# A change to a kernel

A Trainium2 kernel in Tile for eight cores. Each change is traced through the code before it is run; then its result is given, and at the end why.

## The inputs

From the reference program:

~~~python
kernel_name = 'mk_decoder_postln_d1_seqx_r8_27a9ef'
~~~

The reference program's inputs, by name, type and shape, before any split over the cores:

~~~text
x: bfloat16 [32, 128, 128]
ctx_1024: bfloat16 [32, 128, 128]
L0_attn_W_in: bfloat16 [512, 128]
L0_attn_conv_w: bfloat16 [256, 1, 4]
L0_attn_conv_b: bfloat16 [256]
L0_attn_W_x: bfloat16 [96, 256]
L0_attn_W_dt: bfloat16 [256, 64]
L0_attn_b_dt: bfloat16 [256]
L0_attn_A_log: bfloat16 [256, 16]
L0_attn_D_skip: bfloat16 [256]
L0_attn_W_out: bfloat16 [128, 256]
L0_xattn_W_Q: bfloat16 [128, 128]
L0_xattn_W_K: bfloat16 [128, 128]
L0_xattn_W_V: bfloat16 [128, 128]
L0_xattn_W_O: bfloat16 [128, 128]
L0_ffn_w_red: bfloat16 [128, 16]
L0_ffn_wg: bfloat16 [8, 16]
L0_ffn_w1: bfloat16 [8, 128, 512]
L0_ffn_b1: bfloat16 [8, 512]
L0_ffn_w2: bfloat16 [8, 512, 128]
L0_ffn_b2: bfloat16 [8, 128]
~~~

## The kernel

This version passes the check below. Parts that the changes do not touch are left out, as marked.

~~~python
from concourse import bass, mybir
from concourse.kernels.custom_comms.mesh import tile_mesh_allgather_device
from concourse.kernels.custom_comms.operand import get_peer_info
from concourse.libnrt import PhysicalAddress, logical_to_physical_core_id
F32 = mybir.dt.float32
F32R = mybir.dt.float32r
BF = mybir.dt.bfloat16
F16 = mybir.dt.float16
AF = mybir.ActivationFunctionType
OP = mybir.AluOpType
AX = mybir.AxisListType
GROUPS = [list(range(8))]
ALL = ("core_a", "core_b", "hbm")
BIG = float(2 ** 29)
LNEXP = "natural_log_exp_and_others"
def input_shard_spec():
    return {
        "x": (ALL, None, None),
        "ctx_1024": (ALL, None, None),
        "L0_attn_W_dt": (ALL, None),
        "L0_attn_b_dt": (ALL,),
        "L0_attn_A_log": (ALL, None),
        "L0_attn_D_skip": (ALL,),
    }
def kernel(tc, ins, outs):
    nc = tc.nc
    out = outs[0]
    V, S, G, T, SY = nc.vector, nc.scalar, nc.gpsimd, nc.tensor, nc.sync
    def after(a, b):
        tc.add_manual_dep(a.ins, b.ins.name,
                          mybir.DependencyInfo(mybir.DependencyClass.NoSync, mybir.DependencyReason.DATA),
                          reason="order")
    with tc.sbuf_pool(name="sb", bufs=1) as sb:
        def tl(name, shape, dt=F32):
            return sb.tile(shape, dt, name=name)
        pre = S.preload_act_table_set(LNEXP)
        def load(name, shape, src, eng=SY):
            t = tl(name, shape, BF)
            eng.dma_start(out=t[:], in_=src)
            return t
        wd = load("wd", [32, 64], ins["L0_attn_W_dt"][:, :])
        wx = load("wx", [96, 256], ins["L0_attn_W_x"][:, :])
        bdt = tl("bdt", [32, 2], BF)
        V.memset(bdt[:], 0.0)
        SY.dma_start(out=bdt[:, 0:1], in_=ins["L0_attn_b_dt"][:].unsqueeze(1))
        al = load("al", [4, 128], ins["L0_attn_A_log"][:, :].rearrange("(g a) n -> g (a n)", g=4))
        xin = load("xin", [128, 4, 128], ins["x"][:, :, :].rearrange("b t d -> t b d"))
        wz = load("wz", [128, 2, 128], ins["L0_attn_W_in"][256:512, :].rearrange("(c e) d -> e c d", c=2))
        cin = load("cin", [128, 4, 128], ins["ctx_1024"][:, :, :].rearrange("b t d -> t b d"))
        wqkvo = tl("wqkvo", [128, 4, 128], BF)
        for i, n in enumerate("KVQO"):
            SY.dma_start(out=wqkvo[:, i, :], in_=ins["L0_xattn_W_" + n][:, :])
        dsk = load("dsk", [1, 32], ins["L0_attn_D_skip"][:].unsqueeze(0))
        wo_m = load("wo_m", [128, 256], ins["L0_attn_W_out"][:, :])
        wg = load("wg", [8, 16], ins["L0_ffn_wg"][:, :])
        wred = load("wred", [128, 16], ins["L0_ffn_w_red"][:, :])
        rep = tl("rep", [32, 32, 16], BF)
        V.memset(rep[:], 1.0)
        G.affine_select(out=rep[:], in_=rep[:], compare_op=OP.is_equal, fill=0.0, base=0,
                        pattern=[[-1, 32], [0, 16]], channel_multiplier=1)
        rep = rep[:].rearrange("e a n -> e (a n)")
        idb = tl("idb", [128, 128], BF)
        V.memset(idb[:], 1.0)
        G.affine_select(out=idb[:], in_=idb[:], compare_op=OP.is_equal, fill=0.0, base=0,
                        pattern=[[-1, 128]], channel_multiplier=1)
        mask = tl("mask", [128, 4, 32])
        V.memset(mask[:], 1.0)
        G.affine_select(out=mask[:], in_=mask[:], compare_op=OP.is_ge, fill=0.0, base=0,
                        pattern=[[128, 4], [-16, 32]], channel_multiplier=1)
        G.affine_select(out=mask[:], in_=mask[:], compare_op=OP.is_ge, fill=0.0, base=15,
                        pattern=[[-128, 4], [16, 32]], channel_multiplier=-1)
# ... lines 72 to 77 left out
        eps = tl("eps", [128, 1])
        V.memset(eps[:], 1e-5)
        avg = tl("avg", [128, 128], BF)
        V.memset(avg[:], 1.0 / 128)
        sel = tl("sel", [96, 2, 128])
        V.memset(sel[:], 1.0)
        G.affine_select(out=sel[:].rearrange("r c (a n) -> r c a n", a=8), in_=sel[:].rearrange("r c (a n) -> r c a n", a=8),
                        compare_op=OP.is_equal, fill=0.0, base=-64,
                        pattern=[[-16, 2], [0, 8], [-1, 16]], channel_multiplier=1)
        hm = tl("hm", [128, 8])
        G.memset(hm[:], 1.0)
        G.affine_select(out=hm[:], in_=hm[:], compare_op=OP.is_ge, fill=0.0, base=0,
                        pattern=[[-16, 8]], channel_multiplier=1)
        G.affine_select(out=hm[:], in_=hm[:], compare_op=OP.is_ge, fill=0.0, base=15,
                        pattern=[[16, 8]], channel_multiplier=-1)
        tri = tl("tri", [128, 128])
        G.memset(tri[:], 1.0)
        G.affine_select(out=tri[:], in_=tri[:], compare_op=OP.is_ge, fill=0.0, base=0,
                        pattern=[[1, 128]], channel_multiplier=-1)
        pm_cm = tc.psum_pool(name="pm", bufs=1)
        pm = pm_cm.__enter__()
        TAG = dict(pwd="a", pt="v", pal="c", px="c", pwz="c", pu="a", pq="v", pct="c", pk="c", pwo="a", pv="v", py="c", pbc="c", prt="v", ps20="c", ps21="c", fil2="a", psc="c", pxs0="a", pxs1="v", ph10="c", ph11="c", pyT="a", ptr="a", pyb="v", poa="c", pob="c",
                   p10="a", p11="v", pvq0="c", pvq1="c", psum="a", pvar="v", pcx="c", pg="a", pxt="c", pr="v")
        def bank(name, shape, dt=F32):
            tag = TAG[name]
            return pm.tile(shape, dt, name=name, tag=tag, bufs=2 if tag == "c" else 1)
        def bank2(name, shape, dt=F32):
            return pm.tile(shape, dt, name=name, tag="d", bufs=2)
        EN = mybir.EngineType
        tc_cm = tc.manual_schedule(engines={EN.PE, EN.DVE, EN.Activation, EN.Pool})
        tc_cm.__enter__()
        dl = tl("dl", [64, 2], BF)
        dlf = tl("dlf", [96, 1])
# ... lines 111 to 117 left out
        SY.dma_start(out=b2[0:8, :], in_=ins["L0_ffn_b2"][:, :])
        pwd = bank("pwd", [64, 512])
        T.matmul(pwd[:], wd[:], rep, start=True, stop=True)
        wdt = tl("wdt", [64, 512], BF)
        S.copy(wdt[:], pwd[:])
        V.tensor_reduce(out=dlf[:], in_=wx[:], axis=AX.X, op=OP.add)
        V.tensor_copy(out=dl[:, 0:1], in_=dlf[0:64, :])
        V.tensor_tensor(out=dl[:, 1:2], in0=dlf[0:64, :], in1=dl[:, 0:1], op=OP.subtract)
        cen = tl("cen", [128, 128], BF)
        V.tensor_scalar(out=cen[:], in0=idb[:], scalar1=-1.0 / 128, scalar2=None, op0=OP.add)
        nid = tl("nid", [128, 128], BF)
        V.tensor_scalar(out=nid[:], in0=idb[:], scalar1=-1.0, scalar2=None, op0=OP.mult)
        id16 = tl("id16", [128, 128], F16)
        V.tensor_copy(out=id16[:], in_=idb[:])
        idf = tl("idf", [128, 128])
        G.tensor_copy(out=idf[:], in_=idb[:])
        pt = bank("pt", [128, 5, 2])
        for g in range(4):
            T.matmul(pt[:, g, :], rep[:, 128 * g:128 * g + 128], bdt[:], start=(g == 0), stop=False,
                     skip_group_check=True)
        for c in range(2):
            T.matmul(pt[:, 4, c:c + 1], sel[:, c, :], dlf[:], start=False, stop=True, skip_group_check=True)
        for g in range(4):
            T.matmul(pt[:, g, :], wdt[:, 128 * g:128 * g + 128], dl[:], start=False, stop=True, skip_group_check=True)
        pal = bank("pal", [128, 4], BF)
        T.transpose(pal[:], al[:], idb[0:4, 0:4])
        ea = tl("ea", [128, 4])
        S.activation(ea[:], pal[:], AF.Exp)
        t4 = tl("t4", [128, 4])
        V.tensor_reduce(out=t4[:], in_=pt[:, 0:4, :], axis=AX.X, op=OP.add)
        tm = tl("tm", [128, 4])
        V.tensor_scalar(out=tm[:], in0=t4[:], scalar1=30.0, scalar2=None, op0=OP.min)
        bc = tl("bc", [128, 2])
        V.tensor_copy(out=bc[:], in_=pt[:, 4, :])
        nea = tl("nea", [128, 4])
        V.tensor_scalar(out=nea[:], in0=ea[:], scalar1=1e30, scalar2=-1.0, op0=OP.min, op1=OP.mult)
        ex = tl("ex", [128, 4])
        S.activation(ex[:], tm[:], AF.Exp)
        l1 = tl("l1", [128, 4])
        S.activation(l1[:], ex[:], AF.Ln, bias=1.0)
        de = tl("de", [128, 4])
        V.tensor_tensor(out=de[:], in0=t4[:], in1=l1[:], op=OP.max)
        aa = tl("aa", [128, 4])
        V.tensor_tensor(out=aa[:], in0=nea[:], in1=de[:], op=OP.mult)
# ... lines 162 to 165 left out
        V.tensor_tensor(out=bcp[:], in0=bc[:, 0:1], in1=bc[:, 1:2], op=OP.mult)
        px = bank("px", [128, 512], BF)
# ... lines 168 to 170 left out
        V.tensor_scalar(out=wv_[:], in0=de[:], scalar1=bcp[:], scalar2=None, op0=OP.mult)
        lw = tl("lw", [128, 4, 32])
        V.tensor_tensor(out=lw[:], in0=mask[:], in1=wv_[:].unsqueeze(2).to_broadcast([128, 4, 32]), op=OP.mult)
        lwh = tl("lwh", [128, 4, 32], BF)
        V.tensor_copy(out=lwh[:], in_=lw[:])
        lwl = tl("lwl", [128, 4, 32], BF)
        V.tensor_tensor(out=lwl[:], in0=lw[:], in1=lwh[:], op=OP.subtract)
        pwz = bank("pwz", [128, 2, 128], BF)
        for c in range(2):
            T.transpose(pwz[:, c, :], wz[:, c, :], idb[:])
        xT = tl("xT", [128, 512], BF)
        V.tensor_copy(out=xT[:], in_=px[:])
        wf = bank2("wf", [128, 2, 512])
        def warm(n):
            for k in range(n):
                T.matmul(wf[:, k % 2, 0:128], avg[:], idb[:], start=True, stop=True)
        warm(2)
        pu = bank("pu", [128, 32])
# ... lines 189 to 193 left out
        umine = tl("umine", [128, 32])
        V.tensor_copy(out=umine[:], in_=pu[:])
        wzT = tl("wzT", [128, 2, 128], BF)
        V.tensor_copy(out=wzT[:], in_=pwz[:])
        pct = bank2("pct", [128, 2, 1024], BF)
# ... lines 199 to 213 left out
        G.affine_select(out=lin[:], in_=lin[:], compare_op=OP.is_ge, fill=0.0, base=0,
                        pattern=[[1, 8], [-1, 8]], channel_multiplier=0)
        trs = tl("trs", [128, 128], BF)
        G.memset(trs[:], 1.0)
        G.affine_select(out=trs[:], in_=trs[:], compare_op=OP.is_ge, fill=0.0, base=-1,
                        pattern=[[1, 128]], channel_multiplier=-1)
# ... lines 220 to 229 left out
        vpad = tl("vpad", [128, 4, 8, 128], F16)
        G.memset(vpad[:].bitcast(F32), 0.0)
        ohs = idb[:, 0:8].unsqueeze(2).to_broadcast([128, 8, 64])
        wgf = tl("wgf", [8, 16])
        G.tensor_copy(out=wgf[:], in_=wg[:])
        wsq = tl("wsq", [8, 16])
        G.tensor_tensor(out=wsq[:], in0=wgf[:], in1=wgf[:], op=OP.mult)
        wredf = tl("wredf", [128, 16])
        G.tensor_copy(out=wredf[:], in_=wred[:])
        pz = bank2("pz", [128, 2, 512])
# ... lines 240 to 243 left out
        pq = bank("pq", [128, 3, 128], BF)
        for i in range(3):
            T.transpose(pq[:, i, :], wqkvo[:, i, :], idb[:])
        wqT = tl("wqT", [128, 128], F32R)
# ... lines 248 to 250 left out
        V.tensor_copy(out=cT[:], in_=pct[:, 0, 0:512])
        V.tensor_copy(out=wkT[:], in_=pq[:, 0, :])
        V.tensor_copy(out=wvT[:], in_=pq[:, 1, :])
        pwo = bank("pwo", [128, 3, 128])
# ... lines 255 to 258 left out
        V.tensor_copy(out=woc[:], in_=pwo[:])
        V.tensor_scalar(out=wqT[:], in0=pq[:, 2, :], scalar1=0.25, scalar2=None, op0=OP.mult)
        pkv = bank2("pkv", [128, 2, 512])
        pk = pkv[:, 0, :]
        T.matmul(pk, wkT[:], cT[:], start=True, stop=True)
        kT = tl("kT", [128, 512], F16)
# ... lines 265 to 267 left out
        pv = pkv[:, 1, :].rearrange("p (b h d) -> p b h d", b=4, h=8)
        py = bank("py", [128, 2, 128])
# ... lines 270 to 280 left out
        kpad = tl("kpad", [128, 8, 512], F16)
        def vcopy():
            S.copy(vd, pv)
        def kp(E, h):
            E.tensor_scalar(out=kpad[:, h, :], in0=kT[:], scalar1=hm[:, h:h + 1], scalar2=None, op0=OP.mult)
        kp(G, 7)
        kp(G, 6)
        io16 = tl("io16", [128, 960], F16)
# ... lines 289 to 295 left out
        qT = tl("qT", [128, 512], F16)
# ... lines 297 to 303 left out
        c1r, lnv, rs, sqs, pvq = ([None] * 2 for _ in range(5))
        def sqr(h):
            sqs[h] = tl("sq%d" % h, [128, 256], BF)
            S.activation(sqs[h][:], p1s[h][:], AF.Square)
        def c1c(h):
            c1r[h] = tl("c1r%d" % h, [128, 256], F32R)
            V.tensor_copy(out=c1r[h][:], in_=p1s[h][:])
        def var(h):
            pvq[h] = bank("pvq%d" % h, [128, 2, 256])
            T.matmul(pvq[h][:, 0, :], avg[:], sqs[h][:], start=True, stop=True)
        def qpr(h):
            T.matmul(pvq[h][:, 1, :], wqT[:], c1r[h][:], start=True, stop=True)
        def rstd(h):
            lnv[h] = tl("lnv%d" % h, [128, 256])
            S.activation(lnv[h][:], pvq[h][:, 0, :], AF.Ln, bias=eps[:])
            rs[h] = tl("rs%d" % h, [128, 256])
            S.activation(rs[h][:], lnv[h][:], AF.Exp, scale=-0.5)
        def qx(h):
            hs = slice(256 * h, 256 * h + 256)
            V.tensor_tensor(out=qT[:, hs], in0=pvq[h][:, 1, :], in1=rs[h][:], op=OP.mult)
        p1c = tl("p1c", [128, 512])
        def pcp(h):
            S.copy(p1c[:, 256 * h:256 * h + 256], p1s[h][:])
        def xx(h):
            hs = slice(256 * h, 256 * h + 256)
            G.tensor_tensor(out=x1[:, hs], in0=p1c[:, hs], in1=rs[h][:], op=OP.mult)
        kp(V, 0)
        kp(V, 1)
        sqr(0)
        c1c(0)
        var(0)
        qpr(0)
        kp(V, 2)
        sqr(1)
        c1c(1)
        rstd(0)
        var(1)
        qpr(1)
        kp(V, 3)
        vcopy()
        kp(V, 4)
        kp(V, 5)
        qx(0)
        rstd(1)
# ... lines 348 to 351 left out
        gm = tl("gm", [128, 8])
        wss = tl("wss", [8, 1])
        V.tensor_reduce(out=wss[:], in_=wsq[:], axis=AX.X, op=OP.add)
        wn = tl("wn", [8, 1])
        V.tensor_scalar(out=wn[:], in0=wss[:], scalar1=1e-8, scalar2=None, op0=OP.max)
        wl = tl("wl", [8, 1])
        S.activation(wl[:], wn[:], AF.Ln)
        wr = tl("wr", [8, 1])
        S.activation(wr[:], wl[:], AF.Exp, scale=-0.5)
        wgn = tl("wgn", [8, 16])
        wgT = tl("wgT", [16, 8])
        wrT = tl("wrT", [16, 128])
        def gate1():
            V.tensor_scalar(out=wgn[:], in0=wgf[:], scalar1=wr[:], scalar2=None, op0=OP.mult)
        def gate2():
            prt = bank("prt", [128, 2, 128])
            T.transpose(prt[0:16, 0, 0:8], wgn[:], idf[0:8, 0:8])
            T.transpose(prt[0:16, 1, 0:128], wredf[:], idf[:])
            V.tensor_copy(out=wgT[:], in_=prt[0:16, 0, 0:8])
            V.tensor_copy(out=wrT[:], in_=prt[0:16, 1, 0:128])
            return prt
        def gate3(prt):
            T.matmul(prt[:, 0, 8:16], wrT[:], wgT[:], start=True, stop=True)
        def gate4(prt):
            V.tensor_copy(out=gm[:], in_=prt[:, 0, 8:16])
# ... lines 377 to 384 left out
        ps, ee, at, cx, p2, m1, ls, ri, lnv2, rs2, sq2 = ([None] * 4 for _ in range(11))
        with tc.sbuf_pool(name="sa", bufs=4) as sa:
            def st(name, shape, dt=F32):
                return sa.tile(shape, dt, name=name)
            def bsl(b):
                return slice(128 * b, 128 * b + 128)
            def halves(b):
                return [ps[b][0][:], ps[b][1][:]] if b == 2 else [ps[b][:, 0:4, :], ps[b][:, 4:8, :]]
            def SC(b):
                if b == 2:
                    ps[b] = [bank("ps2%d" % j, [128, 4, 128]) for j in range(2)]
                else:
                    ps[b] = bank2("ps", [128, 8, 128])
                for h in range(8):
                    T.matmul(halves(b)[h // 4][:, h % 4, :], kpad[:, h, bsl(b)], qT[:, bsl(b)], start=(h % 4 == 0),
                             stop=False, skip_group_check=True)
            def MX(b):
                m1[b] = st("m1", [128, 1, 128], BF)
                if b == 2:
                    m2 = st("m2", [128, 2, 128], BF)
                    for j in range(2):
                        V.tensor_reduce(out=m2[:, j, :], in_=ps[b][j][:].rearrange("p h q -> p q h"), axis=AX.X, op=OP.max)
                    V.tensor_tensor(out=m1[b][:, 0, :], in0=m2[:, 0, :], in1=m2[:, 1, :], op=OP.max)
                else:
                    V.tensor_reduce(out=m1[b][:, 0, :], in_=ps[b][:].rearrange("p h q -> p q h"), axis=AX.X, op=OP.max)
            def SUB(b):
                for j in range(2):
                    T.matmul(halves(b)[j], nid[:], m1[b][:].to_broadcast([128, 4, 128]),
                             start=False, stop=True, skip_group_check=True)
            def EX(b):
                ee[b] = st("ee", [128, 8, 128], F16)
                if b == 2:
                    for j in range(2):
                        S.activation(ee[b][:, 4 * j:4 * j + 4, :], ps[b][j][:], AF.Exp)
                else:
                    S.activation(ee[b][:], ps[b][:], AF.Exp)
            def SG(b):
                for h in range(8):
                    T.matmul(psum[:, bsl(b)], id16[:], ee[b][:, h, :], start=(h == 0), stop=(h == 7))
            def LS(b):
                ls[b] = st("ls", [128, 128])
                S.activation(ls[b][:], psum[:, bsl(b)], AF.Ln)
            def RI(b):
                ri[b] = st("ri", [128, 1, 128], F16)
                S.activation(ri[b][:, 0, :], ls[b][:], AF.Exp, scale=-1.0)
            def AT(b):
                at[b] = st("at", [128, 8, 128], F16)
                V.tensor_tensor(out=at[b][:], in0=ee[b][:], in1=ri[b][:].to_broadcast([128, 8, 128]), op=OP.mult)
            def CX(b):
                for h in range(8):
                    T.matmul(cx[b][:, 0, :], vpad[:, b, h, :], at[b][:, h, :], start=(h == 0 and b > 1), stop=(h == 7),
                             skip_group_check=True)
            def CC(b, E=S):
                p2[b] = st("cxs", [128, 128])
                (E.copy if E is S else E.tensor_copy)(p2[b][:], cx[b][:, 0, :])
            def XI(b):
                cx[b] = bank("pcx", [128, 2, 128]) if b < 2 else bank2("pcd", [128, 2, 512])[:, :, 0:128]
                T.matmul(cx[b][:, 1, :], idf[:], x1[:, bsl(b)], start=True, stop=False, skip_group_check=True)
            def PO(b):
                T.matmul(cx[b][:, 1, :], woc[:, 2, :], p2[b][:], start=False, stop=True, skip_group_check=True)
            def SQ(b):
                sq2[b] = st("sq2", [128, 128], BF)
                S.activation(sq2[b][:], cx[b][:, 1, :], AF.Square)
            def PV(b):
                T.matmul(pvar[:, bsl(b)], avg[:], sq2[b][:], start=True, stop=True)
            def LV(b):
                lnv2 = st("lnv2", [128, 256])
                S.activation(lnv2[:], pvar[:, 128 * b:128 * b + 256], AF.Ln, bias=eps[:])
                return lnv2
            def RS(lnv2):
                rs2 = st("rs2", [128, 256])
                S.activation(rs2[:], lnv2[:], AF.Exp, scale=-0.5)
                return rs2
            def X2(b, r):
                V.tensor_tensor(out=x2[:, bsl(b)], in0=cx[b][:, 1, :], in1=r, op=OP.mult)
            def x2v(i):
                return x2[:, 256 * (i // 2):256 * (i // 2) + 256].rearrange("d (p i) -> d i p", i=2)[:, i % 2, :]
            def GL(i):
                T.matmul(plg[:, i, :], x2v(i), gm[:], start=True, stop=True)
            def XT(hf):
                pxt = bank("pxt", [128, 2, 128])
                for i in range(2):
                    T.transpose(pxt[:, i, :], x2v(2 * hf + i), idf[:])
                return pxt
            def XC(hf, pxt):
                S.copy(x2t[:, 2 * hf:2 * hf + 2, :], pxt[:])
            def FIL2(n):
                for k in range(n):
                    T.matmul(ph01[:, k % 2, :], id16[:], ee[3][:, 0:4, :], start=True, stop=True)
            def FIL(n, r):
                for k in range(n):
                    T.matmul(fil[:, k % 2, :], id16[:], r, start=True, stop=True)
            SC(0)
            qx(1)
            SC(1)
            MX(0)
            gate1()
# ... lines 482 to 485 left out
            prt = gate2()
            SUB(1)
            EX(1)
            MX(2)
# ... lines 490 to 492 left out
            gate3(prt)
            LS(0)
            RI(0)
            MX(3)
            gate4(prt)
            SUB(2)
            EX(2)
            SG(1)
            LS(1)
            RI(1)
            AT(0)
            SUB(3)
            EX(3)
            AT(1)
# ... lines 507 to 510 left out
            CX(0)
            CC(0, V)
            LS(2)
            RI(2)
            SG(3)
            LS(3)
            RI(3)
            AT(2)
            PO(0)
            CX(1)
            XI(3)
            CC(1)
            SQ(0)
            AT(3)
            pvar = bank("pvar", [128, 512])
            PO(1)
            CX(2)
            PV(0)
            CC(2)
            SQ(1)
            CX(3)
            CC(3)
            PO(2)
            PV(1)
            PO(3)
            lv01 = LV(0)
            SQ(2)
            SQ(3)
            r01 = RS(lv01)
# ... lines 540 to 545 left out
            FIL(4, ee[3][:, 0:2, :])
# ... lines 547 to 570 left out
            def sbias(t, cc):
                for c in range(2):
                    T.matmul(t[:, c, :], b1v[:, :, 2 * cc + c], ohs, start=True, stop=False, skip_group_check=True)
# ... lines 574 to 584 left out
            FIL2(3)
# ... lines 586 to 615 left out
            P = tl("P", [128, 4, 960], F16)
            def PP(i, b0, b1_, E=V):
                E.tensor_scalar(out=P[:, i, b0:b1_], in0=io16[:, b0:b1_], scalar1=slot[:, i:i + 1], scalar2=None,
                                op0=OP.is_equal)
# ... lines 620 to 646 left out
            PT = tl("PT", [128, 8, 512], F16)
            px0, px1 = bank("pxs0", [128, 512]), bank("pxs1", [128, 448])
            def gather0(i):
                T.matmul(px0[:], x2t[:, i, :], P[:, i, 0:512], start=(i == 0), stop=(i == 3))
            def gather1(i):
                T.matmul(px1[:], x2t[:, i, :], P[:, i, 512:960], start=(i == 0), stop=(i == 2))
            def up0(t, cc):
                return [lambda c=c, b=b: T.matmul(
                    t[:, c, 64 * b:64 * b + 64], w1f[:, bass.ds(512 * b + 2 * cc + c, 128, 4)],
                    xs[:, 64 * b:64 * b + 64], start=False, stop=True, skip_group_check=True)
                    for c in range(2) for b in range(8)]
            def up1(t, cc, ev):
                return [lambda b=b: T.matmul(
                    t[:, 64 * b:64 * b + 64], w1f[:, bass.ds(ev[b] + cc, 128, 4)],
                    xs[:, 512 + 64 * b:576 + 64 * b], start=False, stop=True, skip_group_check=True)
                    for b in range(7)]
            def dbias(t, cc):
                T.matmul(t, b1v[:, :, cc], ohb, start=True, stop=False, skip_group_check=True)
            def gelu0(t, cc):
                return S.activation(h[:, 2 * cc:2 * cc + 2, 0:512], t[:], AF.Gelu)
            def gelu1(t, cc):
                return S.activation(h[:, cc, 512:960], t, AF.Gelu)
            def down0(pyT, c):
                return [lambda b=b: T.matmul(
                    pyT[:, 64 * b:64 * b + 64], w2[:, b, c, :], h[:, c, 64 * b:64 * b + 64],
                    start=False, stop=(c == 3), skip_group_check=True) for b in range(8)]
            def down1(pys, b, c, ev):
                if c < 0:
                    T.matmul(pys[:, b % 4, :], ohb[:, b, :], b2[:], start=(b % 4 == 0), stop=False,
                             skip_group_check=True)
                else:
                    T.matmul(pys[:, b % 4, :], h[:, c, 512 + 64 * b:576 + 64 * b],
                             w2f[:, bass.ds(ev[b] + 128 * c, 128)], start=False, stop=(c == 3), skip_group_check=True)
            def scatter(i, k, last=False):
                T.matmul(po[i], PT[:, k, 128 * i:128 * i + 128], ys[:, k, :], start=False, stop=last,
                         skip_group_check=True)
            def ptk(k):
                V.scalar_tensor_tensor(out=PT[:, k, :], in0=bc16[:], scalar=sid[:, k:k + 1], in1=scb[:],
                                       op0=OP.is_equal, op1=OP.mult)
            def run(l):
                for f in l:
                    f()
            def mix(a, b):
                n = 0
                for k, f in enumerate(a):
                    f()
                    while n < len(b) * (k + 1) // len(a):
                        b[n]()
                        n += 1
            eq = tl("eq", [128, 2, 512], F16)
            def ptg(k):
                G.tensor_scalar(out=eq[:, k % 2, :], in0=bc16[:], scalar1=sid[:, k:k + 1], scalar2=None,
                                op0=OP.is_equal)
                G.tensor_tensor(out=PT[:, k, :], in0=eq[:, k % 2, :], in1=scb[:], op=OP.mult)
# ... lines 701 to 704 left out
            gather1(0)
            gather1(1)
            gather1(3)
            for i in range(4):
                T.matmul(pbc[:, 128 * i:128 * i + 128], slh[:, i:i + 1].to_broadcast([128, 128]), id16[:],
                         start=True, stop=True)
            gather1(2)
            V.tensor_copy(out=xs[:, 512:960], in_=px1[:])
            _, ev = nc.values_load_multi_w_load_instructions(
                bei[:], engines=[EN.PE], min_val=0, max_val=3584,
                skip_runtime_bounds_check_because="clamped to 7 * 512 by the tensor_scalar min above")
            S.copy(bc16[:], pbc[:])
            ph10 = [bank("ph1%d" % c, [128, 448]) for c in range(2)]
            dbias(ph10[0][:], 0)
            mix(up1(ph10[0][:], 0, ev), up0(ph00, 0))
            after(gelu0(ph00, 0), pre3)
# ... lines 721 to 725 left out
            dbias(ph10[1][:], 1)
            mix(up1(ph10[1][:], 1, ev), up0(ph01, 1))
            gelu0(ph01, 1)
            gelu1(ph10[1][:], 1)
            pyT = bank("pyT", [128, 512])
            T.matmul(pyT[:], b2[:], ohs, start=True, stop=False, skip_group_check=True)
            ph12 = bank2("ph12", [128, 2, 512])
            dbias(ph12[:, 0, 0:448], 2)
            mix(up1(ph12[:, 0, 0:448], 2, ev), down0(pyT, 0) + down0(pyT, 1))
# ... lines 735 to 737 left out
            mix(up1(ph13[:, 0, 0:448], 3, ev), down0(pyT, 2) + down0(pyT, 3))
# ... lines 739 to 746 left out
            def down(b, c):
                down1(pyb if b > 3 else pya, b, c, ev)
# ... lines 749 to 779 left out
            for t in range(2):
                I = slice(2 * t, 2 * t + 2)
# ... lines 782 to 787 left out
            V.scalar_tensor_tensor(out=nm[:, 0:2], in0=mv[:, 0:2, 0], scalar=-1.0, in1=r3[:, 0:2], op0=OP.mult, op1=OP.mult)
            for i in (0, 1):
                S.activation(mine[:, i, :], po[i], AF.Identity, scale=r3[:, i:i + 1], bias=nm[:, i:i + 1])
            for i in (2, 3):
                V.tensor_scalar(out=mine[:, i, :], in0=po[i], scalar1=mv[:, i, 0:1], scalar2=r3[:, i:i + 1],
                                op0=OP.subtract, op1=OP.mult)
        pm_cm.__exit__(None, None, None)
# ... lines 795 to 798 left out
        with tc.collective(replica_groups=GROUPS, shared_outs=[e[:] for e in every], sems=2) as cc:
            for arm in tc.SwitchCoreId([EN.Pool, EN.SP], n=128):
# ... lines 801 to 809 left out
                for t in range(2):
# ... lines 811 to 815 left out
                    SY.dma_start(out=dst[t][:, 0, :], in_=half[t])
                    SY.dma_start(out=dst[t][:, 1:8, :], in_=every[t][:, 1:8, :])
~~~

## The check

Each version is built for the chip and then run in the instruction-level simulator with its race detector on. The run must end, and the outputs must be finite and agree with the reference within bounds. A version can fail by a data race, a semaphore race, a deadlock, NaN or inf, wrong values, a read of memory that it has not written, or a refusal by the build. The simulator fills memory that was never written with NaN and refuses most reads of bytes that still belong to an earlier tile. Tile gives a tile its slot at its first write; tiles of one tag take their slots in the order in which the code first writes them, while other ready work may be reordered; a deadlock over slots is found when the kernel is built.

## Change 1, to the kernel above

~~~diff
--- before.py
+++ after.py
@@ -46,29 +46,20 @@
         al = load("al", [4, 128], ins["L0_attn_A_log"][:, :].rearrange("(g a) n -> g (a n)", g=4))
         xin = load("xin", [128, 4, 128], ins["x"][:, :, :].rearrange("b t d -> t b d"))
         wz = load("wz", [128, 2, 128], ins["L0_attn_W_in"][256:512, :].rearrange("(c e) d -> e c d", c=2))
+        dsk = load("dsk", [1, 32], ins["L0_attn_D_skip"][:].unsqueeze(0))
         cin = load("cin", [128, 4, 128], ins["ctx_1024"][:, :, :].rearrange("b t d -> t b d"))
         wqkvo = tl("wqkvo", [128, 4, 128], BF)
         for i, n in enumerate("KVQO"):
             SY.dma_start(out=wqkvo[:, i, :], in_=ins["L0_xattn_W_" + n][:, :])
-        dsk = load("dsk", [1, 32], ins["L0_attn_D_skip"][:].unsqueeze(0))
         wo_m = load("wo_m", [128, 256], ins["L0_attn_W_out"][:, :])
         wg = load("wg", [8, 16], ins["L0_ffn_wg"][:, :])
         wred = load("wred", [128, 16], ins["L0_ffn_w_red"][:, :])
-        rep = tl("rep", [32, 32, 16], BF)
-        V.memset(rep[:], 1.0)
-        G.affine_select(out=rep[:], in_=rep[:], compare_op=OP.is_equal, fill=0.0, base=0,
-                        pattern=[[-1, 32], [0, 16]], channel_multiplier=1)
-        rep = rep[:].rearrange("e a n -> e (a n)")
         idb = tl("idb", [128, 128], BF)
         V.memset(idb[:], 1.0)
         G.affine_select(out=idb[:], in_=idb[:], compare_op=OP.is_equal, fill=0.0, base=0,
                         pattern=[[-1, 128]], channel_multiplier=1)
-        mask = tl("mask", [128, 4, 32])
-        V.memset(mask[:], 1.0)
-        G.affine_select(out=mask[:], in_=mask[:], compare_op=OP.is_ge, fill=0.0, base=0,
-                        pattern=[[128, 4], [-16, 32]], channel_multiplier=1)
-        G.affine_select(out=mask[:], in_=mask[:], compare_op=OP.is_ge, fill=0.0, base=15,
-                        pattern=[[-128, 4], [16, 32]], channel_multiplier=-1)
+        def rep(a, b):
+            return idb[0:32, a:b].unsqueeze(2).to_broadcast([32, b - a, 16])
         tio = tl("tio", [128, 128])
         G.iota(tio[:], pattern=[[1, 128]], base=0, channel_multiplier=0,
                allow_small_or_imprecise_dtypes=True)
@@ -79,11 +70,20 @@
         V.memset(eps[:], 1e-5)
         avg = tl("avg", [128, 128], BF)
         V.memset(avg[:], 1.0 / 128)
+        rept = tl("rept", [32, 32, 16], BF)
+        V.tensor_copy(out=rept[:], in_=rep(0, 32))
+        rept = rept[:].rearrange("e a n -> e (a n)")
         sel = tl("sel", [96, 2, 128])
         V.memset(sel[:], 1.0)
         G.affine_select(out=sel[:].rearrange("r c (a n) -> r c a n", a=8), in_=sel[:].rearrange("r c (a n) -> r c a n", a=8),
                         compare_op=OP.is_equal, fill=0.0, base=-64,
                         pattern=[[-16, 2], [0, 8], [-1, 16]], channel_multiplier=1)
+        mask = tl("mask", [128, 4, 32])
+        V.memset(mask[:], 1.0)
+        G.affine_select(out=mask[:], in_=mask[:], compare_op=OP.is_ge, fill=0.0, base=0,
+                        pattern=[[128, 4], [-16, 32]], channel_multiplier=1)
+        G.affine_select(out=mask[:], in_=mask[:], compare_op=OP.is_ge, fill=0.0, base=15,
+                        pattern=[[-128, 4], [16, 32]], channel_multiplier=-1)
         hm = tl("hm", [128, 8])
         G.memset(hm[:], 1.0)
         G.affine_select(out=hm[:], in_=hm[:], compare_op=OP.is_ge, fill=0.0, base=0,
@@ -96,7 +96,7 @@
                         pattern=[[1, 128]], channel_multiplier=-1)
         pm_cm = tc.psum_pool(name="pm", bufs=1)
         pm = pm_cm.__enter__()
-        TAG = dict(pwd="a", pt="v", pal="c", px="c", pwz="c", pu="a", pq="v", pct="c", pk="c", pwo="a", pv="v", py="c", pbc="c", prt="v", ps20="c", ps21="c", fil2="a", psc="c", pxs0="a", pxs1="v", ph10="c", ph11="c", pyT="a", ptr="a", pyb="v", poa="c", pob="c",
+        TAG = dict(pwd="a", pt="v", psl="a", pal="c", px="c", pwz="c", pu="a", pq="v", pct="c", pk="c", pwo="a", pv="v", py="c", pbc="c", prt="v", ps20="c", ps21="c", fil2="a", psc="c", pxs0="a", pxs1="v", ph10="c", ph11="c", pyT="a", ptr="a", pyb="v", poa="c", pob="c",
                    p10="a", p11="v", pvq0="c", pvq1="c", psum="a", pvar="v", pcx="c", pg="a", pxt="c", pr="v")
         def bank(name, shape, dt=F32):
             tag = TAG[name]
@@ -117,12 +117,37 @@
         SY.dma_start(out=b1[0:8, :], in_=ins["L0_ffn_b1"][:, :])
         SY.dma_start(out=b2[0:8, :], in_=ins["L0_ffn_b2"][:, :])
         pwd = bank("pwd", [64, 512])
-        T.matmul(pwd[:], wd[:], rep, start=True, stop=True)
+        T.matmul(pwd[:], wd[:], rep(0, 32), start=True, stop=True)
         wdt = tl("wdt", [64, 512], BF)
         S.copy(wdt[:], pwd[:])
         V.tensor_reduce(out=dlf[:], in_=wx[:], axis=AX.X, op=OP.add)
         V.tensor_copy(out=dl[:, 0:1], in_=dlf[0:64, :])
         V.tensor_tensor(out=dl[:, 1:2], in0=dlf[0:64, :], in1=dl[:, 0:1], op=OP.subtract)
+        pt = bank("pt", [128, 4, 2])
+        for g in range(4):
+            T.matmul(pt[:, g, :], rept[:, 128 * g:128 * g + 128], bdt[:], start=(g == 0), stop=False,
+                     skip_group_check=True)
+        for g in range(4):
+            T.matmul(pt[:, g, :], wdt[:, 128 * g:128 * g + 128], dl[:], start=False, stop=True, skip_group_check=True)
+        pal = bank("pal", [128, 4], BF)
+        T.transpose(pal[:], al[:], idb[0:4, 0:4])
+        psl = bank("psl", [128, 2])
+        for c in range(2):
+            T.matmul(psl[:, c:c + 1], sel[:, c, :], dlf[:], start=True, stop=True)
+        ea = tl("ea", [128, 4])
+        S.activation(ea[:], pal[:], AF.Exp)
+        t4 = tl("t4", [128, 4])
+        V.tensor_reduce(out=t4[:], in_=pt[:], axis=AX.X, op=OP.add)
+        tm = tl("tm", [128, 4])
+        V.tensor_scalar(out=tm[:], in0=t4[:], scalar1=30.0, scalar2=None, op0=OP.min)
+        nea = tl("nea", [128, 4])
+        V.tensor_scalar(out=nea[:], in0=ea[:], scalar1=1e30, scalar2=-1.0, op0=OP.min, op1=OP.mult)
+        ex = tl("ex", [128, 4])
+        S.activation(ex[:], tm[:], AF.Exp)
+        l1 = tl("l1", [128, 4])
+        S.activation(l1[:], ex[:], AF.Ln, bias=1.0)
+        bc = tl("bc", [128, 2])
+        V.tensor_copy(out=bc[:], in_=psl[:])
         cen = tl("cen", [128, 128], BF)
         V.tensor_scalar(out=cen[:], in0=idb[:], scalar1=-1.0 / 128, scalar2=None, op0=OP.add)
         nid = tl("nid", [128, 128], BF)
@@ -131,30 +156,6 @@
         V.tensor_copy(out=id16[:], in_=idb[:])
         idf = tl("idf", [128, 128])
         G.tensor_copy(out=idf[:], in_=idb[:])
-        pt = bank("pt", [128, 5, 2])
-        for g in range(4):
-            T.matmul(pt[:, g, :], rep[:, 128 * g:128 * g + 128], bdt[:], start=(g == 0), stop=False,
-                     skip_group_check=True)
-        for c in range(2):
-            T.matmul(pt[:, 4, c:c + 1], sel[:, c, :], dlf[:], start=False, stop=True, skip_group_check=True)
-        for g in range(4):
-            T.matmul(pt[:, g, :], wdt[:, 128 * g:128 * g + 128], dl[:], start=False, stop=True, skip_group_check=True)
-        pal = bank("pal", [128, 4], BF)
-        T.transpose(pal[:], al[:], idb[0:4, 0:4])
-        ea = tl("ea", [128, 4])
-        S.activation(ea[:], pal[:], AF.Exp)
-        t4 = tl("t4", [128, 4])
-        V.tensor_reduce(out=t4[:], in_=pt[:, 0:4, :], axis=AX.X, op=OP.add)
-        tm = tl("tm", [128, 4])
-        V.tensor_scalar(out=tm[:], in0=t4[:], scalar1=30.0, scalar2=None, op0=OP.min)
-        bc = tl("bc", [128, 2])
-        V.tensor_copy(out=bc[:], in_=pt[:, 4, :])
-        nea = tl("nea", [128, 4])
-        V.tensor_scalar(out=nea[:], in0=ea[:], scalar1=1e30, scalar2=-1.0, op0=OP.min, op1=OP.mult)
-        ex = tl("ex", [128, 4])
-        S.activation(ex[:], tm[:], AF.Exp)
-        l1 = tl("l1", [128, 4])
-        S.activation(l1[:], ex[:], AF.Ln, bias=1.0)
         de = tl("de", [128, 4])
         V.tensor_tensor(out=de[:], in0=t4[:], in1=l1[:], op=OP.max)
         aa = tl("aa", [128, 4])
@@ -178,8 +179,6 @@
         pwz = bank("pwz", [128, 2, 128], BF)
         for c in range(2):
             T.transpose(pwz[:, c, :], wz[:, c, :], idb[:])
-        xT = tl("xT", [128, 512], BF)
-        V.tensor_copy(out=xT[:], in_=px[:])
         wf = bank2("wf", [128, 2, 512])
         def warm(n):
             for k in range(n):
@@ -191,10 +190,12 @@
         T.matmul(pu[:], e0[:], dsk[:], start=False, stop=False)
         for g in range(4):
             T.matmul(pu[:], pw[:, g, :], lwl[:, g, :], start=False, stop=(g == 3))
+        wzT = tl("wzT", [128, 2, 128], BF)
+        V.tensor_copy(out=wzT[:], in_=pwz[:])
         umine = tl("umine", [128, 32])
         V.tensor_copy(out=umine[:], in_=pu[:])
-        wzT = tl("wzT", [128, 2, 128], BF)
-        V.tensor_copy(out=wzT[:], in_=pwz[:])
+        xT = tl("xT", [128, 512], BF)
+        V.tensor_copy(out=xT[:], in_=px[:])
         pct = bank2("pct", [128, 2, 1024], BF)
         for b in range(4):
             T.transpose(pct[:, 0, 128 * b:128 * b + 128], cin[:, b, :], idb[:])
@@ -227,15 +228,15 @@
         rg = tl("rg", [128, 4, 2, 9])
         G.memset(rg[:], 0.0)
         tile_mesh_allgather_device(tc, uall[:], umine[:], "R p f -> S p R f", replica_groups=GROUPS)
-        vpad = tl("vpad", [128, 4, 8, 128], F16)
-        G.memset(vpad[:].bitcast(F32), 0.0)
-        ohs = idb[:, 0:8].unsqueeze(2).to_broadcast([128, 8, 64])
         wgf = tl("wgf", [8, 16])
         G.tensor_copy(out=wgf[:], in_=wg[:])
         wsq = tl("wsq", [8, 16])
         G.tensor_tensor(out=wsq[:], in0=wgf[:], in1=wgf[:], op=OP.mult)
         wredf = tl("wredf", [128, 16])
         G.tensor_copy(out=wredf[:], in_=wred[:])
+        vpad = tl("vpad", [128, 4, 8, 128], F16)
+        G.memset(vpad[:].bitcast(F32), 0.0)
+        ohs = idb[:, 0:8].unsqueeze(2).to_broadcast([128, 8, 64])
         pz = bank2("pz", [128, 2, 512])
         for c in range(2):
             T.matmul(pz[:, c, :], wzT[:, c, :], xT[:], start=True, stop=True)
@@ -282,9 +283,18 @@
         def vcopy():
             S.copy(vd, pv)
         def kp(E, h):
-            E.tensor_scalar(out=kpad[:, h, :], in0=kT[:], scalar1=hm[:, h:h + 1], scalar2=None, op0=OP.mult)
+            if E is S:
+                S.activation(kpad[:, h, :], kT[:], AF.Copy, scale=hm[:, h:h + 1])
+            else:
+                E.tensor_scalar(out=kpad[:, h, :], in0=kT[:], scalar1=hm[:, h:h + 1], scalar2=None, op0=OP.mult)
         kp(G, 7)
         kp(G, 6)
+        kp(V, 0)
+        kp(V, 1)
+        wss = tl("wss", [8, 1])
+        V.tensor_reduce(out=wss[:], in_=wsq[:], axis=AX.X, op=OP.add)
+        wn = tl("wn", [8, 1])
+        V.tensor_scalar(out=wn[:], in0=wss[:], scalar1=1e-8, scalar2=None, op0=OP.max)
         io16 = tl("io16", [128, 960], F16)
         G.iota(io16[:], pattern=[[1, 960]], base=0, channel_multiplier=0, allow_small_or_imprecise_dtypes=True)
         for t in (w1[0:1, 0, 0:1], w2[0:1, 0, 0, 0:1]):
@@ -308,72 +318,62 @@
         def c1c(h):
             c1r[h] = tl("c1r%d" % h, [128, 256], F32R)
             V.tensor_copy(out=c1r[h][:], in_=p1s[h][:])
+        pva = bank2("pva", [128, 2, 512])
         def var(h):
-            pvq[h] = bank("pvq%d" % h, [128, 2, 256])
-            T.matmul(pvq[h][:, 0, :], avg[:], sqs[h][:], start=True, stop=True)
+            T.matmul(pva[:, h, 0:256], avg[:], sqs[h][:], start=True, stop=True)
         def qpr(h):
-            T.matmul(pvq[h][:, 1, :], wqT[:], c1r[h][:], start=True, stop=True)
+            pvq[h] = bank("pvq%d" % h, [128, 256])
+            T.matmul(pvq[h][:], wqT[:], c1r[h][:], start=True, stop=True)
+        def lvar(h):
+            lnv[h] = tl("lnv%d" % h, [128, 256])
+            S.activation(lnv[h][:], pva[:, h, 0:256], AF.Ln, bias=eps[:])
         def rstd(h):
-            lnv[h] = tl("lnv%d" % h, [128, 256])
-            S.activation(lnv[h][:], pvq[h][:, 0, :], AF.Ln, bias=eps[:])
             rs[h] = tl("rs%d" % h, [128, 256])
             S.activation(rs[h][:], lnv[h][:], AF.Exp, scale=-0.5)
         def qx(h):
             hs = slice(256 * h, 256 * h + 256)
-            V.tensor_tensor(out=qT[:, hs], in0=pvq[h][:, 1, :], in1=rs[h][:], op=OP.mult)
+            V.tensor_tensor(out=qT[:, hs], in0=pvq[h][:], in1=rs[h][:], op=OP.mult)
         p1c = tl("p1c", [128, 512])
         def pcp(h):
             S.copy(p1c[:, 256 * h:256 * h + 256], p1s[h][:])
         def xx(h):
             hs = slice(256 * h, 256 * h + 256)
             G.tensor_tensor(out=x1[:, hs], in0=p1c[:, hs], in1=rs[h][:], op=OP.mult)
-        kp(V, 0)
-        kp(V, 1)
+        gm = tl("gm", [128, 8])
+        wl = tl("wl", [8, 1])
+        wr = tl("wr", [8, 1])
+        wgn = tl("wgn", [8, 16])
+        wgT = tl("wgT", [16, 8])
+        wrT = tl("wrT", [16, 128])
+        vcopy()
+        kp(V, 2)
+        kp(V, 3)
+        kp(V, 4)
+        kp(S, 5)
         sqr(0)
+        S.activation(wl[:], wn[:], AF.Ln)
+        S.activation(wr[:], wl[:], AF.Exp, scale=-0.5)
         c1c(0)
+        V.tensor_scalar(out=wgn[:], in0=wgf[:], scalar1=wr[:], scalar2=None, op0=OP.mult)
         var(0)
         qpr(0)
-        kp(V, 2)
+        lvar(0)
         sqr(1)
+        rstd(0)
         c1c(1)
-        rstd(0)
         var(1)
         qpr(1)
-        kp(V, 3)
-        vcopy()
-        kp(V, 4)
-        kp(V, 5)
+        T.transpose(pva[0:16, 1, 256:264], wgn[:], idf[0:8, 0:8])
+        T.transpose(pva[0:16, 1, 384:512], wredf[:], idf[:])
+        lvar(1)
+        rstd(1)
         qx(0)
-        rstd(1)
+        V.tensor_copy(out=wgT[:], in_=pva[0:16, 1, 256:264])
+        V.tensor_copy(out=wrT[:], in_=pva[0:16, 1, 384:512])
         pcp(0)
         pcp(1)
         xx(0)
         xx(1)
-        gm = tl("gm", [128, 8])
-        wss = tl("wss", [8, 1])
-        V.tensor_reduce(out=wss[:], in_=wsq[:], axis=AX.X, op=OP.add)
-        wn = tl("wn", [8, 1])
-        V.tensor_scalar(out=wn[:], in0=wss[:], scalar1=1e-8, scalar2=None, op0=OP.max)
-        wl = tl("wl", [8, 1])
-        S.activation(wl[:], wn[:], AF.Ln)
-        wr = tl("wr", [8, 1])
-        S.activation(wr[:], wl[:], AF.Exp, scale=-0.5)
-        wgn = tl("wgn", [8, 16])
-        wgT = tl("wgT", [16, 8])
-        wrT = tl("wrT", [16, 128])
-        def gate1():
-            V.tensor_scalar(out=wgn[:], in0=wgf[:], scalar1=wr[:], scalar2=None, op0=OP.mult)
-        def gate2():
-            prt = bank("prt", [128, 2, 128])
-            T.transpose(prt[0:16, 0, 0:8], wgn[:], idf[0:8, 0:8])
-            T.transpose(prt[0:16, 1, 0:128], wredf[:], idf[:])
-            V.tensor_copy(out=wgT[:], in_=prt[0:16, 0, 0:8])
-            V.tensor_copy(out=wrT[:], in_=prt[0:16, 1, 0:128])
-            return prt
-        def gate3(prt):
-            T.matmul(prt[:, 0, 8:16], wrT[:], wgT[:], start=True, stop=True)
-        def gate4(prt):
-            V.tensor_copy(out=gm[:], in_=prt[:, 0, 8:16])
         x2 = tl("x2", [128, 512])
         x2t = tl("x2t", [128, 4, 128], F16)
         mx = tl("mx", [128, 4])
@@ -411,11 +411,11 @@
                 for j in range(2):
                     T.matmul(halves(b)[j], nid[:], m1[b][:].to_broadcast([128, 4, 128]),
                              start=False, stop=True, skip_group_check=True)
-            def EX(b):
-                ee[b] = st("ee", [128, 8, 128], F16)
+            def EX(b, j=None):
+                if not j:
+                    ee[b] = st("ee", [128, 8, 128], F16)
                 if b == 2:
-                    for j in range(2):
-                        S.activation(ee[b][:, 4 * j:4 * j + 4, :], ps[b][j][:], AF.Exp)
+                    S.activation(ee[b][:, 4 * j:4 * j + 4, :], ps[b][j][:], AF.Exp)
                 else:
                     S.activation(ee[b][:], ps[b][:], AF.Exp)
             def SG(b):
@@ -475,75 +475,74 @@
                 for k in range(n):
                     T.matmul(fil[:, k % 2, :], id16[:], r, start=True, stop=True)
             SC(0)
-            qx(1)
+            T.matmul(pva[:, 0, 256:264], wrT[:], wgT[:], start=True, stop=True)
+            V.tensor_copy(out=gm[:], in_=pva[:, 0, 256:264])
             SC(1)
             MX(0)
-            gate1()
+            qx(1)
             SC(2)
             MX(1)
             SUB(0)
             EX(0)
-            prt = gate2()
+            MX(2)
             SUB(1)
             EX(1)
-            MX(2)
             SC(3)
             psum = bank("psum", [128, 512])
             SG(0)
-            gate3(prt)
+            MX(3)
+            SUB(2)
             LS(0)
+            EX(2, 0)
             RI(0)
-            MX(3)
-            gate4(prt)
-            SUB(2)
-            EX(2)
+            EX(2, 1)
+            AT(0)
             SG(1)
             LS(1)
-            RI(1)
-            AT(0)
             SUB(3)
             EX(3)
+            RI(1)
             AT(1)
             XI(0)
             XI(1)
             XI(2)
             SG(2)
+            LS(2)
             CX(0)
             CC(0, V)
-            LS(2)
             RI(2)
+            AT(2)
             SG(3)
             LS(3)
-            RI(3)
-            AT(2)
             PO(0)
             CX(1)
+            CC(1)
+            RI(3)
+            AT(3)
+            SQ(0)
             XI(3)
-            CC(1)
-            SQ(0)
-            AT(3)
             pvar = bank("pvar", [128, 512])
+            CX(2)
+            CC(2)
             PO(1)
-            CX(2)
             PV(0)
-            CC(2)
             SQ(1)
             CX(3)
+            PV(1)
+            lv01 = LV(0)
             CC(3)
             PO(2)
-            PV(1)
+            r01 = RS(lv01)
+            SQ(2)
             PO(3)
-            lv01 = LV(0)
-            SQ(2)
             SQ(3)
-            r01 = RS(lv01)
             PV(2)
             PV(3)
             X2(0, r01[:, 0:128])
             X2(1, r01[:, 128:256])
             r23 = RS(LV(2))
             fil = bank("fil2", [128, 2, 256])
-            FIL(4, ee[3][:, 0:2, :])
+            FIL(2, ee[3][:, 0:2, :])
             pg = bank("pg", [128, 512])
             plg = pg[:, 0:32].rearrange("p (i e) -> p i e", i=4)
             GL(0)
@@ -582,7 +581,6 @@
             for i in range(4):
                 T.matmul(prk[:, i + 1:5, :], oneb[:], oh[:, i:i + 1, :].to_broadcast([128, 4 - i, 8]),
                          start=False, stop=(i == 3), skip_group_check=True)
-            FIL2(3)
             sbias(ph01, 1)
             V.tensor_scalar(out=rg[:, :, 1, 8], in0=im[:], scalar1=128.0, scalar2=-576.0, op0=OP.mult, op1=OP.add)
             su = tl("su", [128, 4])
@@ -702,40 +700,42 @@
                 gather0(i)
             for j in range(2):
                 S.copy(xs[:, 256 * j:256 * j + 256], px0[:, 256 * j:256 * j + 256])
+            for i in range(4):
+                T.matmul(pbc[:, 128 * i:128 * i + 128], slh[:, i:i + 1].to_broadcast([128, 128]), id16[:],
+                         start=True, stop=True)
+            S.copy(bc16[:], pbc[:])
             gather1(0)
             gather1(1)
             gather1(3)
-            for i in range(4):
-                T.matmul(pbc[:, 128 * i:128 * i + 128], slh[:, i:i + 1].to_broadcast([128, 128]), id16[:],
-                         start=True, stop=True)
+            run(up0(ph00, 0))
+            after(gelu0(ph00, 0), pre3)
             gather1(2)
             V.tensor_copy(out=xs[:, 512:960], in_=px1[:])
+            run(up0(ph01, 1))
+            gelu0(ph01, 1)
+            ph10 = [bank("ph1%d" % c, [128, 448]) for c in range(2)]
+            dbias(ph10[0][:], 0)
             _, ev = nc.values_load_multi_w_load_instructions(
                 bei[:], engines=[EN.PE], min_val=0, max_val=3584,
                 skip_runtime_bounds_check_because="clamped to 7 * 512 by the tensor_scalar min above")
-            S.copy(bc16[:], pbc[:])
-            ph10 = [bank("ph1%d" % c, [128, 448]) for c in range(2)]
-            dbias(ph10[0][:], 0)
-            mix(up1(ph10[0][:], 0, ev), up0(ph00, 0))
-            after(gelu0(ph00, 0), pre3)
+            run(up1(ph10[0][:], 0, ev))
             gelu1(ph10[0][:], 0)
             ptg(7)
             ptg(6)
             for k in range(4):
                 ptk(k)
-            dbias(ph10[1][:], 1)
-            mix(up1(ph10[1][:], 1, ev), up0(ph01, 1))
-            gelu0(ph01, 1)
-            gelu1(ph10[1][:], 1)
             pyT = bank("pyT", [128, 512])
             T.matmul(pyT[:], b2[:], ohs, start=True, stop=False, skip_group_check=True)
+            dbias(ph10[1][:], 1)
+            mix(up1(ph10[1][:], 1, ev), down0(pyT, 0) + down0(pyT, 1))
+            gelu1(ph10[1][:], 1)
             ph12 = bank2("ph12", [128, 2, 512])
             dbias(ph12[:, 0, 0:448], 2)
-            mix(up1(ph12[:, 0, 0:448], 2, ev), down0(pyT, 0) + down0(pyT, 1))
+            mix(up1(ph12[:, 0, 0:448], 2, ev), down0(pyT, 2) + down0(pyT, 3))
             gelu1(ph12[:, 0, 0:448], 2)
             ph13 = bank2("ph13", [128, 2, 512])
             dbias(ph13[:, 0, 0:448], 3)
-            mix(up1(ph13[:, 0, 0:448], 3, ev), down0(pyT, 2) + down0(pyT, 3))
+            run(up1(ph13[:, 0, 0:448], 3, ev))
             pre4 = gelu1(ph13[:, 0, 0:448], 3)
             p4 = S.preload_act_table_set(LNEXP)
             after(p4, pre4)
@@ -785,12 +785,12 @@
                     V.bn_aggr(out=mv[:, i, :], in_=stt[:, i, :])
                 after(S.activation(lv3[:, I], mv[:, I, 1], AF.Ln, bias=eps[:]), p4)
                 S.activation(r3[:, I], lv3[:, I], AF.Exp, scale=-0.5)
-            V.scalar_tensor_tensor(out=nm[:, 0:2], in0=mv[:, 0:2, 0], scalar=-1.0, in1=r3[:, 0:2], op0=OP.mult, op1=OP.mult)
             for i in (0, 1):
-                S.activation(mine[:, i, :], po[i], AF.Identity, scale=r3[:, i:i + 1], bias=nm[:, i:i + 1])
-            for i in (2, 3):
                 V.tensor_scalar(out=mine[:, i, :], in0=po[i], scalar1=mv[:, i, 0:1], scalar2=r3[:, i:i + 1],
                                 op0=OP.subtract, op1=OP.mult)
+            V.scalar_tensor_tensor(out=nm[:, 2:4], in0=mv[:, 2:4, 0], scalar=-1.0, in1=r3[:, 2:4], op0=OP.mult, op1=OP.mult)
+            for i in (2, 3):
+                S.activation(mine[:, i, :], po[i], AF.Identity, scale=r3[:, i:i + 1], bias=nm[:, i:i + 1])
         pm_cm.__exit__(None, None, None)
         tc_cm.__exit__(None, None, None)
         every = [tl("every%d" % t, [128, 8, 256], BF) for t in range(2)]
@@ -813,5 +813,7 @@
                         peer = PhysicalAddress.from_phys(logical_to_physical_core_id(arm.logical + q))
                         inc += get_peer_info(peer, root).peer_dma_mask.bit_count()
                     cc.wait_inc(cc.sems[t], inc, acquire=[every[t][:, 1:8, :]])
+                for t in range(2):
                     SY.dma_start(out=dst[t][:, 0, :], in_=half[t])
+                for t in range(2):
                     SY.dma_start(out=dst[t][:, 1:8, :], in_=every[t][:, 1:8, :])
~~~

### Trace

**Step 1. Hunks in order.**
- `dsk` load earlier on `SY`. Tile `rep` becomes a function, a broadcast view of `idb`. `rept` is a V copy of it. `mask` moves down.
- `TAG` gains `psl="a"`. `pt` shrinks to [128,4,2], and the two `sel` products go to `psl` [128,2]. `cen`, `nid`, `id16`, `idf` follow later.
- V order becomes `wzT`, `umine`, `xT`.
- `vpad` memset falls behind the gate casts on G.
- `kp` gains an S form. `kp(V,0)`, `kp(V,1)`, `wss`, `wn` rise.
- New `pva` (tag d, two banks) takes the variance and gate products. `pvq` (tag c) becomes [128,256]. `prt` is unused.
- `EX(b, j)` splits batch 2. The attention calls are reordered.
- `FIL(4)` becomes `FIL(2)`, and `FIL2(3)` goes.
- MLP: `pbc`, `up0`, `values_load`, `pyT` are reordered.
- Tail: engines for output rows 0,1 and 2,3 swap, and `nm[:, 2:4]` is used. Final DMAs come after both waits.

**Step 2. `rep`, `rept`.** Does the view match the old tile? `idb[0:32, a:b].unsqueeze(2).to_broadcast([32, b - a, 16])` is 1 where row equals column, repeated 16 times, which is what the old select built. `rep(0, 32)` is [32,32,16], 512 moving columns over 32 partitions, against `wd` [32,64] and `pwd` [64,512], one full bank. Both operands are BF. `rept` is copied after the `idb` select and flattened to [32,512]. Its slices 0:128 to 384:512 pair with `bdt` [32,2]. No printed line still indexes `rep` as a tensor; left-out lines cannot be checked for that.

**Step 3. `pt` and `psl`.** `pt` g=0 has `start=True` and clears its bank's bits; g=1..3 find them clear and overwrite. The four `wdt` products then add. `t4` reduces [128,4,2] to [128,4]. In `psl`, c=0 writes column 0 and c=1 starts again. By the Trainium skill's PSUM page a starting matmul clears bits and not data, so column 0 survives, and nothing accumulates later. `bc` reads both columns. Slot a: `pwd` is last read by `S.copy(wdt...)`, before `psl`. `psl` is last read by the `bc` copy, before `pu`. There is no cycle.

**Step 4. `xT` copied later.** Does a tag-c tile need `px`'s slot sooner? Order is `pal`, `px`, `pwz`, then `py`. `pwz` can take `pal`'s slot after `ea`. `py` comes well after the `xT` copy. The first printed read of `xT` is the `pz` product, also later. `pu` feeds `umine` ahead of the allgather, as needed.

**Step 5. `kpad` coverage.** G writes 7 and 6, V writes 0,1 and then 2,3,4, S writes 5. All eight heads precede `SC(0)`. The S form is `AF.Copy` with `scale=hm[:, 5:6]`, a [128,1] fp32 pointer, and fp16 output. The Trainium skill's ScalarE page gives scale as an immediate or per-partition pointer and lists copy in every table set, so `LNEXP` serves. `kT` and `hm` precede it.

**Step 6. Gate chain.** `wsq` (G) goes to `wss`, `wn` (V), `wl`, `wr` (S), `wgn` (V), and the transposes on PE, in emission order. S runs `vcopy`, `kp(S,5)`, `sqr(0)`, `wl`, `wr`. `vcopy` needs the `vpad` memset on G and the `pv` product; the product's line is left out, but its region precedes. `wl` through `wrT` are allocated ahead of use.

**Step 7. `pva` bytes.** Bank 0 columns 0:256 hold variance 0, bank 1 columns 0:256 variance 1. Transposes land in bank 1 at 256:264 and 384:512, partitions 0:16. Could they damage variance 1 before `lvar(1)` reads it? Columns are disjoint and only bits are cleared. `wgT` and `wrT` read exactly the written ranges. The gate product goes to bank 0, 256:264, after `lvar(0)`, and `gm` reads it. Both operands are fp32 with K=16. S and V accesses to bank 1 are both tracked by Tile, hence serialised.

**Step 8. Slots of tag d.** Does the extra tile close a wait cycle? First writes run `wf`, `pct`, `pz`, `pkv`, `pva`, `ps`(0), `ps`(1), `ps`(3), `pcd`(2), `pcd`(3). `ps`(0) needs `pkv` free: `vcopy` now stands before `sqr(0)`. `ps`(1) needs `pva` free: its last access is `V.tensor_copy(out=gm[:], in_=pva[:, 0, 256:264])`, printed between `SC(0)` and `SC(1)`. That copy precedes `MX(0)` on V and waits only on PE work before `SC(1)`. `ps`(3) takes the slot after `EX(0)`. XI(2) follows `EX(1)`, and XI(3) follows `EX(3)`. Readers of `pz` are left out; their lines precede `var(0)`.

**Step 9. Tag c and v.** `SC(2)` needs `pvq0` and `pvq1`, freed by `qx(0)` and `qx(1)`; `qx(1)` is printed just ahead. XI(0), XI(1) need both `ps2` halves, freed by `EX(2, 0)` and `EX(2, 1)`. `pvar` follows `p11`, last read by `pcp(1)`.

**Step 10. Attention by batch.** `EX(2, 0)` has `not j` true and allocates; `EX(2, 1)` keeps the tile and writes heads 4:8. SG(2) and AT(2) follow. Batch 0: SG, LS, RI, AT, CX, CC, PO, SQ, PV. Batch 1: XI(1) starts the bank before CX(1), whose h=0 finds clear bits. CC(1) is before PO(1), then SQ(1), PV(1). Batch 3: RI(3), AT(3), XI(3), CX(3), CC(3), PO(3), SQ(3), PV(3). `LV(0)` reads `pvar[:, 0:256]` after PV(0) and PV(1), and `LV(2)` after PV(2) and PV(3). S reaches SQ(0) only after LS(3), CC(1), RI(3); these depend on PE work ahead of XI(3), so PE and S cannot wait on each other.

**Step 11. Fillers.** `FIL(2)` still writes k=0 and 1, all of `fil`. `FIL2(3)` wrote `ph01`, which `sbias` restarts with `start=True` per bank, so its data was discarded.

**Step 12. MLP.** `pbc` is written before `S.copy(bc16...)`. `up0(ph00, 0)` needs `xs[:, 0:512]`, copied above. `gather1` order is 0,1,3,2, start on 0 and stop on 2, in a bank that `up0` does not touch. `ev` is loaded before its first use in `up1`. `pyT` starts once with `b2`, then `down0` 0,1 after `gelu0(ph00, 0)`, and 2,3 after `gelu0(ph01, 1)`. `mix` with 7 and 16 entries reaches 2 of 16 at k=0, 9 at k=3, and 16 at k=6, so all run. `ph12` and `ph13` reuse d slots that both `gelu0` calls have freed. Tag c for `ph10` follows the `bc16` copy.

**Step 13. Tail.** V computes (po − mean)·r3 for rows 0,1. S computes r3·po − mean·r3 for rows 2,3. These are equal forms. `nm[:, 2:4]` needs four columns; the `nm` allocation is left out, so this stays open, though the old explicit 0:2 slice is compatible with a wider tile. The waits keep their counts and `acquire`. Delaying stores past the second wait removes no increment printed here; send lines are left out.

**Step 14. Weighing.** No printed line yields a fault. Riskiest is `pva` in the two-slot tag d, closed by the `gm` copy ahead of `SC(1)`. Residual doubts are the width of `nm`, hidden uses of `rep`, and the Copy activation with a pointer scale. The forecast is a pass.

Verdict before the run: it passes the check (chance of passing: 84 in 100).

### Result

The version passed the check.

## Why change 1 passed

A near version deadlocked:

~~~text
concourse.bass_interp.DeadlockException: Deadlock detected!
Tile ps_436 (needed by I-437, InstMatmult from kernel.py::399) is waiting for a slot of tag 'd' of pool 'pm' (bufs=2); all of that tag's slots are held by ps_427, pva_369.
If the tiles on a line above must be live at the same time, raise bufs= for their tag or give some of them another tag.
Core 0, ins I-438, InstMatmult from kernel.py::399 deadlocked waiting for instruction I-437, InstMatmult from kernel.py::399 to start in instruction I-438
Core 0, ins I-439, InstMatmult from kernel.py::399 deadlocked waiting for instruction I-438, InstMatmult from kernel.py::399 to start in instruction I-439
[cut]
~~~

From that version to this one:

~~~diff
--- before.py
+++ after.py
@@ -476,9 +476,9 @@
                     T.matmul(fil[:, k % 2, :], id16[:], r, start=True, stop=True)
             SC(0)
+            T.matmul(pva[:, 0, 256:264], wrT[:], wgT[:], start=True, stop=True)
+            V.tensor_copy(out=gm[:], in_=pva[:, 0, 256:264])
             SC(1)
             MX(0)
             qx(1)
-            T.matmul(pva[:, 0, 256:264], wrT[:], wgT[:], start=True, stop=True)
-            V.tensor_copy(out=gm[:], in_=pva[:, 0, 256:264])
             SC(2)
             MX(1)
~~~

The riskiest place is tag `d`, where `bank2` passes `bufs=2`. `SC(0)` has taken one slot and `pva` holds the other. `SC(1)` allocates a third `d` tile, so `pva`'s last accesses must come first.

They do: after `SC(0)` come `T.matmul(pva[:, 0, 256:264], wrT[:], wgT[:], ...)` and the copy of `pva[:, 0, 256:264]` into `gm`. Neither needs anything from `SC(1)`. The slot then frees and `SC(1)` takes it.

The near version put both lines after `SC(1)`, `MX(0)` and `qx(1)`. Its message names `ps_436`, needed by I-437, waiting for tag `d` with slots held by `ps_427` and `pva_369`. I-437 is likely the first matmul of `SC(1)`. Under `tc.manual_schedule` with PE listed, the gate matmul on `pva` stands behind it, so `pva` could never be released. `ps_427`, likely batch 0's tile, could not help: `SUB(0)` and `EX(0)` come later still.

The message states the slot limit; the code gives the order. This is a deadlock over slots, so the near version gives no program.

On a chip. No chip run of this version is shown, and a pass in the simulator leaves that open.

The trace in hindsight. The forecast was right. Step 8 decided it: it listed the tag `d` first writes, saw that `ps`(1) needs `pva`'s slot, and closed this with the `gm` copy and the PE work it waits on before `SC(1)`; the near version had the gate matmul behind `SC(1)` on PE.

Step 13 is false in "Delaying stores past the second wait": `cc.wait_inc` here executes nothing, and of these stores it delays only those that read its acquired buffer, `every[t][:, 1:8, :]`, so the `half[t]` stores wait for no count.

Steps 9 and 12 rested on left-out lines: that `pcp(1)` reads `p11`, and that `ph00` and `ph01` held the `d` slots. Step 6 assumed the `pv` product. The pass settles for the simulator the doubts over `nm`'s width, hidden uses of `rep`, and the Copy with a pointer scale.

To carry over. When a change adds a tile to a two-slot PSUM tag in manually ordered code, list that tag's first writes and check that each tile's last access, and all it waits for, stands before the engine reaches the first write that needs the slot.
